# A change to a kernel

A Trainium2 kernel in raw Bass. Each change is traced through the code before it is run; then its result is given, and at the end why.

## The inputs

From the reference program:

~~~python
kernel_name = 'mk_seq_preln_d4_jaxref_r8_d91d40'
~~~

The reference program's inputs, by name, type and shape:

~~~text
L0_attn_x: float32 [4, 512, 128]
L0_attn_w_qkv: float32 [384, 128]
L0_attn_w_o: float32 [128, 128]
L0_ffn_q_node_w: float32 [15, 128]
L0_ffn_q_node_b: float32 [15]
L0_ffn_q_w1: float32 [16, 128, 64]
L0_ffn_q_b1: float32 [16, 64]
L0_ffn_q_w2: float32 [16, 64, 128]
L0_ffn_q_b2: float32 [16, 128]
L0_ffn_k_node_w: float32 [15, 128]
L0_ffn_k_node_b: float32 [15]
L0_ffn_k_w1: float32 [16, 128, 64]
L0_ffn_k_b1: float32 [16, 64]
L0_ffn_k_w2: float32 [16, 64, 128]
L0_ffn_k_b2: float32 [16, 128]
L0_ffn_v_node_w: float32 [15, 128]
L0_ffn_v_node_b: float32 [15]
L0_ffn_v_w1: float32 [16, 128, 64]
L0_ffn_v_b1: float32 [16, 64]
L0_ffn_v_w2: float32 [16, 64, 128]
L0_ffn_v_b2: float32 [16, 128]
L1_attn_Wq: float32 [128, 128]
L1_attn_Wk: float32 [128, 128]
L1_attn_Wv: float32 [128, 128]
L1_attn_Wout: float32 [128, 128]
L1_attn_bout: float32 [128]
L1_ffn_router_w: float32 [128, 16]
L1_ffn_router_b: float32 [16]
L1_ffn_w_gate: float32 [16, 128, 176]
L1_ffn_w_up: float32 [16, 128, 176]
L1_ffn_w_down: float32 [16, 176, 128]
L1_ffn_sw_gate: float32 [128, 176]
L1_ffn_sw_up: float32 [128, 176]
L1_ffn_sw_down: float32 [176, 128]
L2_attn_in_proj_w: float32 [256, 128]
L2_attn_conv_w: float32 [128, 1, 4]
L2_attn_conv_b: float32 [128]
L2_attn_x_proj_w: float32 [33, 128]
L2_attn_dt_proj_w: float32 [128, 1]
L2_attn_dt_proj_b: float32 [128]
L2_attn_A_log: float32 [128, 16]
L2_attn_out_proj_w: float32 [128, 128]
L2_ffn_Wg: float32 [128, 8]
L2_ffn_W1: float32 [8, 128, 256]
L2_ffn_W2: float32 [8, 128, 256]
L2_ffn_W3: float32 [8, 256, 128]
L3_attn_W_in: float32 [128, 128]
L3_attn_b_in: float32 [128]
L3_attn_W_gx: float32 [128, 128]
L3_attn_b_gx: float32 [128]
L3_attn_W_ga: float32 [128, 128]
L3_attn_b_ga: float32 [128]
L3_attn_a_param: float32 [128]
L3_attn_W_out: float32 [128, 128]
L3_attn_b_out: float32 [128]
L3_ffn_weight: float32 [8, 128, 128]
L3_ffn_bias: float32 [8, 128]
L3_ffn_router_weight: float32 [8, 128]
L3_ffn_router_bias: float32 [8]
~~~

## The kernel

This version passes the check below. Parts that the changes do not touch are left out, as marked.

~~~python
from contextlib import ExitStack
import numpy as np
import concourse.bass as bass
from concourse import mybir
F32 = mybir.dt.float32
BF16 = mybir.dt.bfloat16
U32 = mybir.dt.uint32
ALU = mybir.AluOpType
ACT = mybir.ActivationFunctionType
AX = mybir.AxisListType
P = 128
D = 128
NB, S = 4, 512
# ... lines 14 to 34 left out
NSTATE, DCONV = 16, 4
# ... lines 36 to 67 left out
    before = np.triu(np.ones((P, P), np.float32), 1)
# ... lines 69 to 74 left out
def build(nc, a, out):
    with ExitStack() as ctx:
# ... lines 77 to 80 left out
        def sem(name):
            if name not in held:
                held[name] = ctx.enter_context(nc.semaphore(name))
            return held[name]
# ... lines 85 to 88 left out
        sumrow, before, iota = sb("sumrow", [P, 4]), sb("before", [P, P], BF16), sb("iota", [P, 16])
# ... lines 90 to 122 left out
        a_neg = sb("a_neg", [P, NSTATE])
# ... lines 124 to 145 left out
        part_r, part_b = view(14336, S)[0:2 * NSTATE], view(14848, S // 2, BF16)[0:2 * NSTATE]
# ... lines 147 to 149 left out
        probsT0 = view(6656, TT * S).rearrange("p (k s) -> p k s", k=TT)
        gates = view(8704, S // 2, BF16)
        leaf = view(8960, S)
        token_sum, value_sum, attn0 = (sb(n, [P, NB]) for n in ("token_sum", "value_sum", "attn0"))
        expT = view(0, 4096).rearrange("p (r j s) -> p r j s", r=2, j=4)
        qparts = view(9856, 768, BF16).rearrange("p (i s) -> p i s", i=PARTS)
        kparts = view(10624, 768, BF16).rearrange("p (i s) -> p i s", i=PARTS)
        qrem, krem = view(11392, S), view(11904, S)
        vT1, vtok = view(6656, S), view(7168, S).rearrange("p (t h d) -> p t h d", t=TT, h=HEADS)
        headmax = view(7680, 2 * TT * 4).rearrange("p (r t j) -> p r t j", r=2, t=TT)
        maxrem = view(7712, 2 * TT * 4).rearrange("p (r t j) -> p r t j", r=2, t=TT)
        maxparts = view(7744, TT * PARTS * 4, BF16).rearrange("p (r t i j) -> p r t i j", r=2, t=TT, i=PARTS)
        sum_inv = view(7792, TT * 4).rearrange("p (t j) -> p t j", t=TT)
        max_rows = view(7808, S, BF16).rearrange("p (r s) -> p r s", r=2)
        head_raw, head_out = view(8320, S), view(8832, S)
        inv_rows = view(9344, S).rearrange("p (t j c) -> p t j c", t=TT, j=4)
        gact0 = view(0, 2 * S).rearrange("p (r s) -> p r s", r=2)
        prod0 = view(2048, 2 * S).rearrange("p (r s) -> p r s", r=2)
        hid0 = view(4096, 2 * S).rearrange("p (r s) -> p r s", r=2)
        def by_expert(at):
            return view(at, NT * E1).rearrange("p (t e) -> p t e", t=NT)
        def by_choice(n, dt=F32):
            return view(5632 + n * K1 * NT, K1 * NT, dt).rearrange("p (k t) -> p k t", k=K1)
        prob1, first1, second1, place_first, place_second = (by_expert(4096 + 256 * n) for n in range(5))
        top1 = view(5376, NT * 8).rearrange("p (t k) -> p t k", t=NT)
        top1_at = view(5504, NT * 8, U32).rearrange("p (t k) -> p t k", t=NT)
        expert_at, place, beyond, base, scatter_f, gather_f, pair_weight = (by_choice(n) for n in range(7))
        scatter_at, gather_at = by_choice(7, U32), by_choice(8, U32)
        peak1, sum1, sum1_inv = (view(5920 + NT * n, NT) for n in range(3))
        chosen1 = view(6016, NT * E1 // 2, BF16).rearrange("p (t e) -> p t e", t=NT)
        h_rows = view(6208, NT * D).rearrange("p (t d) -> p t d", t=NT)
        gathered = view(6208, 2 * NT * D).rearrange("p (t k d) -> p t k d", t=NT, k=K1)
        shared_act0, shared_act1, shared_hid0, shared_hid1 = (view(8256 + S * n, S) for n in range(4))
        x_in = view(10304, 2 * PT * D).rearrange("p (r t d) -> p r t d", r=2, t=PT)
        xT_in = view(11584, 2 * P).rearrange("p (r t) -> p r t", r=2)
        gate_act = view(11840, 2 * F1).rearrange("p (r f) -> p r f", r=2)
        hid_rows = view(12192, 4 * P).rearrange("p (r f) -> p r f", r=2)
        hidT = view(0, 4 * P).rearrange("p (r f t) -> p r f t", r=2, f=2)
        y_rows = view(512, 2 * PT * D).rearrange("p (r t d) -> p r t d", r=2, t=PT)
        zeros = view(10240, 2560)
        def batches(at):
            return view(at, NB * S).rearrange("p (b s) -> p b s", b=NB)
        def ring(at, n):
# ... lines 193 to 200 stand in the diff
        weight_parts = view(6208, NT * KSTACK // 2, BF16).rearrange("p (t n) -> p t n", t=NT)
        sel3 = batches(8192)
        RP = 4
        picked = ring(512, RP)
        q_bounce = nc.dram_tensor("q_bounce", [HEADS, PARTS, DH, S], BF16, kind="Internal").ap()
        k_bounce = nc.dram_tensor("k_bounce", [HEADS, PARTS, DH, S], BF16, kind="Internal").ap()
        expert_in = nc.dram_tensor("expert_in", [E1 * CAP, D], F32, kind="Internal").ap()
        expert_out = nc.dram_tensor("expert_out", [E1 * CAP, D], F32, kind="Internal").ap()
        x_ready, ln_done = sem("x_ready"), sem("ln_done")
        GTILES = 4 * TT
        STACKS, BOUNCES = 16 * PARTS * (1 + PARTS), 16 * 2 * PARTS
        stacked, max_stacked = ([sem(f"{n}{g}") for g in range(GROUPS)] for n in ("stacked", "max_stacked"))
        PAIR_LOADS = 16 * 5
        gathered_sem, x_loaded, y_stored = ([sem(f"{n}{g}") for g in range(m)] for n, m in
                                            (("gathered", NB), ("x_loaded", 2), ("y_stored", 2)))
        ATTN0, FFN0, ATTN1, FFN1, ATTN2, FFN2, ATTN3, FFN3 = range(8)
        def x_before(stage):
            return NB * (stage + 1)
        def outs_before(stage):
            return NB * (FFN0, FFN1, ATTN2, ATTN3).index(stage)
        setup = sem("setup")
        SETUP = ("eye_b", "hid1", "logits1", "chosen1", "places1", "dt_rep", "a_neg", "xpad", "parts2", "gap2", "apar", "apar_8",
                 "apar_16", "parts3")
        def run_tiles(engine, steps):
            per = 2 * PT
            def turn_of(u, begin):
                for c in range(per):
                    for k, step in enumerate(steps):
                        if step is None:
                            continue
                        if c >= k:
                            step(u, c - k, per * u + c - k, begin)
                        elif not begin:
                            step(u - 1, per + c - k, per * (u - 1) + per + c - k, False)
            turn_of(0, True)
            with engine.Fori(1, E1 // 4) as u:
                turn_of(u, False)
            last = E1 // 4 - 1
            for c in range(len(steps) - 1):
                for k, step in enumerate(steps):
                    if step is not None and k > c:
                        step(last, per + c - k, per * last + per + c - k, False)
        block = ctx.enter_context(nc.Block())
        @block.sync
        def _(sp):
# ... lines 246 to 290 left out
            load("attn2_loaded", a_neg[:], a["L2_attn_A_log"])
# ... lines 292 to 362 left out
            sp.wait_ge(sem("scattered"), 16 * K1 * NT)
            for q in range(2):
                load_tokens(q)
            for q in range(2, NPAIR + 2):
                if q < NPAIR:
                    sp.wait_ge(sem("xT1_ready"), PT * (q - 1))
                    load_tokens(q)
                    sp.wait_ge(sem("hid1_ready"), PT * (q - 1))
                    load_gate_up(q)
                sp.wait_ge(sem("y1_ready"), PT * (q - 1))
                if q < NPAIR:
                    load_down(q)
                sp.dma_start(pair_out[q - 2], y_rows[:, q % 2]).then_inc(y_stored[q % 2], 16)
            orr = out.rearrange("(t p) d -> p t d", p=P)
            for b in range(NB):
                sp.wait_ge(sem("out_rows"), b + 1)
                sp.dma_start(orr[:, b * TT:(b + 1) * TT, :], rows[:, b * TT:(b + 1) * TT, :]).then_inc(sem("stored"), 16)
            sp.wait_ge(sem("stored"), 16 * NB)
        @block.gpsimd
        def _(pool):
            clears = [(wraw, 0.0), (b2[:], 0.0), (node_b[:], 0.0), (eps[:], EPS), (one[:], 1.0), (woT[:], 0.0),
                      (zeros, 0.0), (shared_down[:], 0.0), (down_[:], 0.0), (v32[:], 0.0), (qstack[64:P, :, :], 0.0), (kstack[64:96, :, :], 0.0),
                      (kstack[96:P, :, :], 1.0), (wparts[:], 0.0), (ones_b[:], 1.0), (bias3[:], 0.0), (router1_row[:], 0.0),
                      (router3_row[:], 0.0)]
            assert len(clears) == N_CLEARED - 1
            for n, (t, value) in enumerate(clears):
                if n >= 1:
                    pool.wait_ge(sem("cleared"), n)
                pool.memset(t, value).then_inc(sem("cleared"), 1)
            pool.wait_ge(sem("cleared"), N_CLEARED - 1)
            pool.memset(v32[:, :, :, DH], 1.0).then_inc(sem("cleared"), 1)
            pool.wait_ge(setup, SETUP.index("places1") + 1)
            pool.wait_ge(sem("h_rows_ready"), NB)
            pool.wait_ge(sem("table_cleared"), 32)
            for t in range(NT):
                for k in range(K1):
                    nc.gpsimd.indirect_dma_start(
                        out=expert_in, out_offset=bass.IndirectOffsetOnAxis(ap=scatter_at[:, k, t:t + 1], axis=0),
                        in_=h_rows[:, t, :], in_offset=None, bounds_check=E1 * CAP - 1, oob_is_err=False).then_inc(sem("scattered"), 16)
            for r in range(2):
                pool.wait_ge(y_stored[r], 16 * (NPAIR // 2))
            for t in range(NT):
                for k in range(K1):
# ... lines 406 to 420 stand in the diff
                return psum[:, n, 0:m]
            def mm(out_, w, r, start=True, stop=True, **kw):
                return nc.tensor.matmul(out_, w, r, start=start, stop=stop, **kw)
            def norm_steps(s):
                n = NB * s
                def subtract_mean(b):
                    pe.wait_ge(x_ready, n + b + 1)
                    if b >= 2:
                        pe.wait_ge(sem("ln_squared"), n + b - 1)
                    mm(bank(b % 2), center[:], x[:, b, :]).then_inc(sem("ln_centered"), 1)
                def variance(b):
                    pe.wait_ge(sem("ln_squared"), n + b + 1)
                    if b >= 2:
                        pe.wait_ge(sem("ln_std"), n + b - 1)
                    for t in range(TT):
                        m = mm(psum[:, 2 + b % 2, t:t + 1], squares[:, b % 2, t * P:(t + 1) * P], mean[:, 0:1],
                               skip_group_check=True)
                    m.then_inc(sem("ln_var"), 1)
                def spread_rstd(b):
                    pe.wait_ge(sem("ln_diag"), n + b + 1)
                    if b >= 2:
                        pe.wait_ge(ln_done, n + b - 1)
                    mm(bank(4 + b % 2), ones[:], diag[:, b % 2, :]).then_inc(sem("ln_spread"), 1)
                return subtract_mean, variance, spread_rstd
            def center_one(s, b, at):
                n = NB * s
                pe.wait_ge(x_ready, n + b + 1)
                if b >= 1:
                    pe.wait_ge(ln_done, n + b)
                mm(bank(at), center[:], x[:, b, :]).then_inc(sem("ln_centered"), 1)
            def variance_one(s, b, at):
                pe.wait_ge(sem("ln_squared"), NB * s + b + 1)
                for t in range(TT):
                    m = mm(psum[:, at, t:t + 1], squares_one[:, t * P:(t + 1) * P], mean[:, 0:1], skip_group_check=True)
                m.then_inc(sem("ln_var"), 1)
            def spread_one(s, b, at):
                pe.wait_ge(sem("ln_diag"), NB * s + b + 1)
                mm(bank(at), ones[:], diag_one).then_inc(sem("ln_spread"), 1)
            def layer_norm(s, beside={}):
                subtract_mean, variance, spread_rstd = norm_steps(s)
                if s == 0:
                    pe.wait_ge(sem("ln_consts"), 48)
                    pe.wait_ge(x_ready, NB)
# ... lines 464 to 509 left out
            def out_of(b, i):
                f, c = divmod(i, HCH)
# ... lines 512 to 529 left out
            def hidden_chunk(b, i):
                f, c = divmod(i, HCH)
# ... lines 532 to 597 left out
            def score_for_max(b, g, i, first, ring=2):
                j, t = divmod(i, TT)
# ... lines 600 to 602 left out
                if i >= ring or not first:
                    pe.wait_ge(sem("maxed"), n * GTILES + i - ring + 1)
                mm(bank(i % ring), qstack[0:96, 4 * g + j, t * P:(t + 1) * P], kstack[0:96, 4 * g + j, :]).then_inc(sem("scores1"), 1)
# ... lines 606 to 612 left out
            def score(b, g, i, first):
                kt, j = divmod(i, 4)
# ... lines 615 to 653 left out
            def attend_batch(b, first, last):
                for g in range(GROUPS):
# ... lines 656 to 658 left out
                    for kt in range(TT):
                        for j in range(4):
# ... lines 661 to 666 left out
                            elif j == 1 and not begin:
# ... lines 668 to 765 left out
            def tile(c):
                p, j = divmod(c, PT)
# ... lines 768 to 811 left out
                    m = nc.tensor.transpose(psum[:, 6 + b % 2, t * P:(t + 1) * P], gathered[:, b * TT + t, 0, :], eye[:])
                m.then_inc(sem("batch_out"), 1)
            def project_in(b):
                pe.wait_ge(ln_done, NB * ATTN2 + b + 1)
                mm(bank(b % 2), wT[:, WX2, :], h[:, b, :])
                mm(bank(2 + b % 2), wT[:, WZ2, :], h[:, b, :]).then_inc(sem("proj2_done"), 1)
            def convolve(b):
                pe.wait_ge(sem("xin_ready"), b + 1)
                if b >= 2:
                    pe.wait_ge(sem("xconv_ready"), b - 1)
                for k in range(DCONV):
                    m = mm(bank(4 + b % 2), conv_diag[:, k, :], xpad[:, b, k:k + S], k == 0, k == DCONV - 1)
                m.then_inc(sem("conv_ready"), 1)
            def state_inputs(b):
                pe.wait_ge(sem("xconv_ready"), b + 1)
                mm(bank(2 + b % 2), wT[:, WSSM, :], xconv[:, b, :])
                mm(bank(4 + b % 2), dt_rep[:], xconv[:, b, :]).then_inc(sem("ssm_done"), 1)
            turn_back(0)
            for b in range(NB + 1):
                if b < NB:
                    subtract_mean(b)
                if b >= 1:
                    project_in(b - 1)
                    convolve(b - 1)
                if b + 1 < NB:
                    turn_back(b + 1)
                if b < NB:
                    if b >= 2:
                        pe.wait_ge(sem("bc_parts"), b - 1)
                    variance(b)
                if b >= 1:
                    state_inputs(b - 1)
                if b < NB:
                    spread_rstd(b)
            pe.wait_ge(sem("bc_parts"), NB)
            def add_state(b, n):
                pe.wait_ge(sem("read_ready"), b * NSTATE + n + 1)
                mm(bank(6), eye[:], read[:, n % 2, :], n == 0, n == NSTATE - 1).then_inc(sem("y_added"), 1)
            def project_out(b):
                pe.wait_ge(sem("ygate_ready"), b + 1)
                mm(bank(7), wT[:, WOUT2, :], ygate[:]).then_inc(sem("batch_out"), 1)
            def spread_b(b, n):
                mm(bank(n % 2), pick[:, n, :], wparts[:, b, :]).then_inc(sem("b_done"), 1)
# ... lines 855 to 861 stand in the diff
                    mm(bank(2 + n % RC), pick[:, NSTATE + n, :], wparts[:, b, :]).then_inc(sem("c_done"), 1)
                    if n == RC and not begin:
                        project_out(b - 1)
                    if n >= RC:
                        add_state(b, n - RC)
                    elif not begin:
                        add_state(b - 1, NSTATE + n - RC)
            spread_b(0, 0)
            spread_b(0, 1)
            for b in range(NB):
                states(b, b == 0, b == NB - 1)
            for n in range(NSTATE - RC, NSTATE):
                add_state(NB - 1, n)
            project_out(NB - 1)
            stage_norm(FFN2)
            pe.wait_ge(sem("ffn2_loaded"), 64)
            score_tokens(wg2[:], E2, 6)
            NC = 2 * E2
            def up2(b, i):
                e, k = divmod(i, 2)
                s0 = 2 * (i % 2)
                mm(bank(s0), w1_2[:, e, k * P:(k + 1) * P], h[:, b, :])
                mm(bank(s0 + 1), w2_2[:, e, k * P:(k + 1) * P], h[:, b, :]).then_inc(sem("up2_done"), 1)
            for i in range(2):
                up2(0, i)
            turn_weights(1, 4)
            def down2(b, i):
                e, k = divmod(i, 2)
                pe.wait_ge(sem("hid2_ready"), b * NC + i + 1)
                m = mm(bank(7), w3_2[:, e, k, :], hid0[:, i % 2, :], i == 0, i == NC - 1)
                m.then_inc(sem("down2_done"), 1)
            def experts2(b, begin):
                for i in range(NC):
                    e, k = divmod(i, 2)
                    if i >= 2 or not begin:
                        pe.wait_ge(sem("gact2_ready"), b * NC + i - 1)
                        pe.wait_ge(sem("prod2_ready"), b * NC + i - 1)
                        up2(b, i)
                    if k == 0:
                        if e >= 2 or not begin:
                            pe.wait_ge(sem("hid2_ready"), b * NC + 2 * (e - 1))
                        mm(bank(4 + e % 2), pick[:, e, :], wparts[:, b, :]).then_inc(sem("weights_spread"), 1)
                    if i == 1 and not begin:
# ... lines 905 to 907 left out
                    elif not begin:
# ... lines 909 to 933 left out
            def experts3(b, begin):
                for e in range(E3):
# ... lines 936 to 944 left out
                    elif not begin:
# ... lines 946 to 957 left out
        def _(act):
            def bank(n, m=S):
                return psum[:, n, 0:m]
            def f(out_, in_, func, **kw):
                return nc.scalar.activation(out_, in_, func, **kw)
            def center_and_square(n, b):
# ... lines 964 to 966 left out
                f(centered[:, b, :], bank(b % 2), ACT.Copy)
# ... lines 968 to 971 left out
            def center_and_square_one(s, b, at):
                act.wait_ge(sem("ln_centered"), NB * s + b + 1)
                f(centered_one, bank(at), ACT.Copy)
# ... lines 975 to 986 left out
            for k in range(3):
                act.wait_ge(sem("w_turned"), k + 1)
                f(wT[:, 4 * k:4 * k + 4, :], bank(4 + k).rearrange("p (n d) -> p n d", n=4), ACT.Copy).then_inc(sem("wT_ready"), 1)
            layer_norm(ATTN0)
            act.wait_ge(sem("attn0_mm"), 1)
            f(value_sum[:], psum[:, 0, 0:NB], ACT.Copy).then_inc(sem("attn0_out"), 1)
            act.wait_ge(sem("attn0_mm"), 2)
            f(attn0[:], psum[:, 1, 0:NB], ACT.Copy).then_inc(sem("attn0_out"), 1)
# ... lines 995 to 997 left out
            def trees(b, last):
# ... lines 999 to 1001 left out
                for i in range(0, n_hid, 2):
                    t, c = divmod(i, HCH)
# ... lines 1004 to 1009 left out
                    if i in (HCH + 2, 2 * HCH + 2):
                        act.wait_ge(sem("tree_out"), b * 3 + t)
                        f((qT0, kT0)[t - 1], bank(2 + t), ACT.Copy).then_inc(sem("qkv0_ready"), 1)
# ... lines 1013 to 1015 left out
                f(v0, bank(5), ACT.Copy).then_inc(sem("qkv0_ready"), 1)
                def copy_turned(t):
                    act.wait_ge(sem("probs_turned0"), b * TT + t + 1)
                    f(probsT0[:, :, t * P:(t + 1) * P], bank((2, 6)[t % 2]).rearrange("p (k q) -> p k q", k=TT),
                      ACT.Copy).then_inc(sem("probsT0"), 1)
                for t in range(TT):
# ... lines 1022 to 1024 left out
                    f(probs0[:, t % 2, :], bank(t % 2), ACT.Exp, bias=small[:, 1, t:t + 1], scale=SCALE0,
# ... lines 1026 to 1032 left out
            def copy_vT(b):
                act.wait_ge(sem("qkv1_done"), 3 * b + 3)
                f(vT1, bank(6), ACT.Copy).then_inc(sem("vT_ready"), 1)
            def copy_max_rows(b, g):
# ... lines 1037 to 1040 left out
                f(max_rows[0:4 * PARTS, g % 2, :], psum[0:4 * PARTS, 6, :], ACT.Copy).then_inc(sem("max_rows_ready"), 1)
            def copy_heads(b, g):
# ... lines 1043 to 1046 left out
                f(head_raw, bank(4), ACT.Copy).then_inc(sem("head_raw_ready"), 1)
            def exp_batch(b, first, last):
                for g in range(GROUPS):
                    n = GROUPS * b + g
                    begin = first and g == 0
                    for kt in range(TT):
                        for j in range(4):
# ... lines 1054 to 1057 left out
                            f(expT[:, kt % 2, j, :], bank(2 + i % 2), ACT.Exp).then_inc(sem("exp1"), 1)
# ... lines 1059 to 1075 left out
            f(prob1, prob1, ACT.Exp).then_inc(sem("act_setup"), 1)
            for b in range(NB):
                act.wait_ge(sem("h_turned"), b + 1)
                f(h_rows[:, b * TT:(b + 1) * TT, :], bank(1 + b % 2).rearrange("p (t d) -> p t d", t=TT),
                  ACT.Copy).then_inc(sem("h_rows_ready"), 1)
# ... lines 1081 to 1086 left out
            def copy_in(u, c, n, begin):
                act.wait_ge(sem("x1_turned"), n + 1)
                if c >= 2 or not begin:
                    act.wait_ge(sem("up1_done"), n - 1)
                f(xT_in[:, c % 2, :], psum[:, c % 2, 0:P], ACT.Copy).then_inc(sem("xT1_ready"), 1)
            def gate(u, c, n, begin):
                act.wait_ge(sem("up1_done"), n + 1)
                if c >= 2 or not begin:
                    act.wait_ge(sem("hid1_ready"), n - 1)
                f(gate_act[:, c % 2, :], psum[:, 2 + c % 2, 0:F1], ACT.Silu).then_inc(sem("gate1_ready"), 1)
            def copy_out(u, c, n, begin):
                r = c // PT
                act.wait_ge(sem("y1_done"), n + 1)
                if c % PT == 0 and not begin:
                    act.wait_ge(y_stored[r], 16 * u)
                f(y_rows[:, r, c % PT, :], psum[:, 6 + c % 2, 0:D], ACT.Copy).then_inc(sem("y1_ready"), 1)
            run_tiles(act, (copy_in, gate, None, copy_out))
            act.wait_ge(sem("attn2_loaded"), 80)
            f(a_neg[:], a_neg[:], ACT.Exp).then_inc(sem("act_setup"), 1)
            act.wait_ge(setup, SETUP.index("a_neg") + 1)
            def conv_silu(b):
                act.wait_ge(sem("conv_ready"), b + 1)
                f(xconv[:, b, :], bank(4 + b % 2), ACT.Silu, bias=conv_b[:]).then_inc(sem("xconv_ready"), 1)
            def softplus(b):
                n = 3 * b
                for i in range(2):
                    act.wait_ge(sem("dtv_ready"), b + i + 1)
                    f(dtl[:, b + i, :], dtv[:, b + i, :], ACT.Abs).then_inc(sem("dtl_step"), 1)
                for i in range(2):
                    act.wait_ge(sem("dtl_step"), n + i + 1)
                    f(dtl[:, b + i, :], dtl[:, b + i, :], ACT.Exp, scale=-1.0).then_inc(sem("dtl_step"), 1)
                for i in range(2):
                    act.wait_ge(sem("dtl_step"), n + 2 + i + 1)
                    f(dtl[:, b + i, :], dtl[:, b + i, :], ACT.Ln, bias=one[:]).then_inc(sem("dtl_step"), 1)
            for b in range(NB + 1):
                if b < NB:
                    center_and_square(NB * ATTN2, b)
                if b >= 1:
                    act.wait_ge(sem("proj2_done"), b)
                    f(xpad[:, b - 1, DCONV - 1:], bank((b - 1) % 2), ACT.Copy).then_inc(sem("xin_ready"), 1)
                    f(zgate[:, b - 1, :], bank(2 + (b - 1) % 2), ACT.Silu).then_inc(sem("zgate_ready"), 1)
                    conv_silu(b - 1)
                if b < NB:
                    deviation(NB * ATTN2, b)
                if b == NB - 1:
# ... lines 1132 to 1155 stand in the diff
                    if k == 2:
                        f(sel3[0:E3, b, :], psum[0:E3, at + b, :], ACT.Copy)
                    f(wparts[:, b, :], psum[0:KSTACK, at + b, :], ACT.Copy).then_inc(sem("route_parts"), 1)
            layer_norm(FFN2)
            act.wait_ge(setup, SETUP.index("gap2") + 1)
            f(sum1, peak1, ACT.Exp).then_inc(sem("act_setup"), 1)
            copy_parts(1, 4)
            NC = 2 * E2
            with act.Fori(0, NB) as b:
                for i in range(NC):
                    act.wait_ge(sem("up2_done"), b * NC + i + 1)
                    if i >= 2:
                        act.wait_ge(sem("prod2_ready"), b * NC + i - 1)
                    f(gact0[:, i % 2, :], bank(2 * (i % 2)), ACT.Silu).then_inc(sem("gact2_ready"), 1)
            layer_norm(ATTN3)
            act.wait_ge(sem("attn3_loaded"), 16 * 9)
            f(a_par[:, 1:2], a_par[:, 0:1], ACT.Abs).then_inc(sem("act_setup"), 1)
            act.wait_ge(sem("act_setup"), 4)
            f(a_par[:, 1:2], a_par[:, 1:2], ACT.Exp, scale=-1.0).then_inc(sem("act_setup"), 1)
            act.wait_ge(sem("act_setup"), 5)
            f(a_par[:, 1:2], a_par[:, 1:2], ACT.Ln, bias=one[:]).then_inc(sem("act_setup"), 1)
            act.wait_ge(setup, SETUP.index("apar_16") + 1)
            for b in range(NB):
                act.wait_ge(sem("proj3_done"), b + 1)
                f(xw[:, b, :], bank(b), ACT.Identity, bias=b_3[:, W_IN:W_IN + 1]).then_inc(sem("xw_ready"), 1)
            for b in range(NB):
                act.wait_ge(sem("proj3_done"), NB + b + 1)
                f(gx[:, b, :], bank(4 + b % 2), ACT.Sigmoid, bias=b_3[:, W_GX:W_GX + 1]).then_inc(sem("gx_ready"), 1)
                f(ga[:, b, :], bank(6 + b % 2), ACT.Sigmoid, bias=b_3[:, W_GA:W_GA + 1]).then_inc(sem("ga_ready"), 1)
            for b in range(NB):
                act.wait_ge(sem("ga_ready"), b + 1)
                f(dec[:, b, :], ga[:, b, :], ACT.Exp, scale=a_par[:, 2:3])
                f(drv[:, b, :], ga[:, b, :], ACT.Exp, scale=a_par[:, 3:4]).then_inc(sem("drv_step"), 1)
            for b in range(NB):
                act.wait_ge(sem("drv_step"), b + 1)
                f(drv[:, b, :], drv[:, b, :], ACT.Sqrt, scale=-1.0, bias=one[:]).then_inc(sem("drv_ready"), 1)
            layer_norm(FFN3)
            copy_parts(2, 1)
            for b in range(NB):
                act.wait_ge(sem("x_turned"), NB + b + 1)
                f(rows[:, b * TT:(b + 1) * TT, :], bank(b).rearrange("p (t d) -> p t d", t=TT), ACT.Copy).then_inc(sem("out_rows"), 1)
        @block.vector
        def _(dve):
            v = nc.vector
            def bank(n, m=S):
                return psum[:, n, 0:m]
# ... lines 1202 to 1215 left out
            def spread_factors(n, b):
# ... lines 1217 to 1221 left out
                for t in range(TT):
                    m = v.tensor_scalar(diag[:, b % 2, t * P:(t + 1) * P], eye[:], ln_rstd_t[:, b, t:t + 1], None, ALU.mult)
                m.then_inc(sem("ln_diag"), 1)
            def normalize(n, b):
                dve.wait_ge(sem("ln_spread"), n + b + 1)
                v.tensor_tensor(h[:, b, :], centered[:, b, :], bank(4 + b % 2), ALU.mult).then_inc(ln_done, 1)
# ... lines 1228 to 1236 left out
            def spread_factors_one(s, b):
# ... lines 1238 to 1241 left out
                for t in range(TT):
                    m = v.tensor_scalar(diag_one[:, t * P:(t + 1) * P], eye[:], ln_rstd_t[:, b, t:t + 1], None, ALU.mult)
                m.then_inc(sem("ln_diag"), 1)
            def normalize_one(s, b, at):
                dve.wait_ge(sem("ln_spread"), NB * s + b + 1)
                v.tensor_tensor(h[:, b, :], centered_one, bank(at), ALU.mult).then_inc(ln_done, 1)
# ... lines 1248 to 1262 left out
            def cut(b, tag, src, scale, parts, rem):
                st = Steps(tag + "_step", b, PARTS)
                st.did(v.tensor_scalar(parts(0), src, scale, None, ALU.mult))
                st.then(lambda: v.scalar_tensor_tensor(rem, src, scale, parts(0), ALU.mult, ALU.subtract))
# ... lines 1267 to 1291 left out
            def relu(b, i):
                t, c = divmod(i, HCH)
# ... lines 1294 to 1297 left out
            def trees(b, last):
# ... lines 1299 to 1309 left out
                for t in range(TT):
# ... lines 1311 to 1313 left out
                    v.tensor_scalar(small[:, 1, t:t + 1], small[:, 0, t:t + 1], -SCALE0, None, ALU.mult).then_inc(sem("shift0"), 1)
# ... lines 1315 to 1319 left out
                    v.tensor_scalar(probs0[:, t % 2, :], probs0[:, t % 2, :], small[:, 3, t:t + 1], None, ALU.mult).then_inc(sem("probs0"), 1)
# ... lines 1321 to 1340 left out
            def maximum(b, g, i, ring=2):
                j, t = divmod(i, TT)
                dve.wait_ge(sem("scores1"), (GROUPS * b + g) * GTILES + i + 1)
                v.reduce_max(headmax[:, g % 2, t, j:j + 1], bank(i % ring), AX.X).then_inc(sem("maxed"), 1)
# ... lines 1345 to 1356 left out
            def divide_heads(b, g):
# ... lines 1358 to 1361 left out
                v.tensor_tensor(head_out, head_raw, bank(5), ALU.mult).then_inc(sem("head_out_ready"), 1)
# ... lines 1363 to 1446 left out
            st.then(lambda: v.tensor_tensor(prob1, prob1, each(sum1_inv, E1), ALU.mult))
# ... lines 1448 to 1454 left out
            for k in range(K1):
                st.did(v.tensor_tensor(pair_weight[:, k, :], top1[:, :, k], sum1_inv, ALU.mult))
            st.did(v.tensor_scalar(base, expert_at, float(CAP), None, ALU.mult))
            def shared_products(b):
                for n, (src, gates_, dst, rr) in enumerate(((5, shared_act0, shared_hid0, slice(0, P)),
# ... lines 1460 to 1464 left out
                    m = v.tensor_tensor(dst[rr], psum[rr, src, :], gates_[rr], ALU.mult)
# ... lines 1466 to 1471 left out
            for oh, dst in ((first1, place_first), (second1, place_second)):
                st.did(v.tensor_tensor(dst, scores1, oh, ALU.mult))
# ... lines 1474 to 1478 left out
            st.did(v.scalar_tensor_tensor(pair_weight, place, float(CAP), pair_weight, ALU.is_lt, ALU.mult))
            st.did(v.tensor_tensor(scatter_f, place, base, ALU.add))
            st.then(lambda: v.scalar_tensor_tensor(scatter_f, beyond, SKIP, scatter_f, ALU.mult, ALU.add))
# ... lines 1482 to 1488 left out
            def hidden_rows(u, c, n, begin):
# ... lines 1490 to 1492 left out
                v.tensor_tensor(hid_rows[:, c % 2, 0:F1], psum[:, 2 + c % 2, F1:2 * F1], gate_act[:, c % 2, :],
                                ALU.mult).then_inc(sem("hid1_ready"), 1)
# ... lines 1495 to 1500 left out
            def combine(b):
                dve.wait_ge(gathered_sem[b], 16 * K1 * TT)
                for t in range(b * TT, (b + 1) * TT):
                    m = v.tensor_scalar(gathered[:, t, 0, :], gathered[:, t, 0, :], pair_weight[:, 0, t:t + 1], None, ALU.mult)
                m.then_inc(sem("max_step"), 1)
                dve.wait_ge(sem("max_step"), NB * GROUPS * PARTS + b + 1)
                for t in range(b * TT, (b + 1) * TT):
                    m = v.scalar_tensor_tensor(gathered[:, t, 0, :], gathered[:, t, 1, :], pair_weight[:, 1, t:t + 1],
                                               gathered[:, t, 0, :], ALU.mult, ALU.add)
                m.then_inc(sem("combined"), 1)
            def add_routed(b):
                dve.wait_ge(sem("batch_out"), b + outs_before(FFN1) + 1)
                add_to_x(b, 6 + b % 2)
            dve.wait_ge(sem("wT_ready"), 3)
            v.tensor_scalar(dt_rep[:], ones[:], wT[:, WSSM, 2 * NSTATE:2 * NSTATE + 1], None, ALU.mult).then_inc(setup, 1)
            dve.wait_ge(sem("act_setup"), 2)
            v.tensor_scalar(a_neg[:], a_neg[:], -1.0, None, ALU.mult).then_inc(setup, 1)
            for k in range(DCONV):
                v.tensor_scalar(conv_diag[:, k, :], eye[:], conv_w[:, k:k + 1], None, ALU.mult)
            v.memset(xpad[:, :, 0:DCONV - 1], 0.0).then_inc(setup, 1)
            def state_inputs(b):
                dve.wait_ge(sem("ssm_done"), b + 1)
                v.tensor_scalar(dtv[:, b, :], bank(4 + b % 2), dt_w[:], dt_b[:], ALU.mult, ALU.add).then_inc(sem("dtv_ready"), 1)
                bcp = psum[0:2 * NSTATE, 2 + b % 2, :]
                st = Steps("k_step", b, 4, NB * PARTS)
                st.did(v.tensor_copy(wparts[0:32, b, :], bcp))
                st.then(lambda: v.tensor_tensor(part_r, bcp, wparts[0:32, b, :], ALU.subtract))
                st.then(lambda: v.tensor_copy(part_b, part_r))
                st.then(lambda: v.tensor_copy(wparts[32:64, b, :], part_b))
                st.end()
                v.tensor_tensor(wparts[64:96, b, :], part_r, part_b, ALU.subtract).then_inc(sem("bc_parts"), 1)
            combine(0)
            add_routed(0)
            def steps_taken(b):
                for i in range(2):
                    dve.wait_ge(sem("dtl_step"), 3 * b + 4 + i + 1)
                    dve.wait_ge(sem("dtv_ready"), b + i + 1)
                    v.scalar_tensor_tensor(dt[:, b + i, :], dtv[:, b + i, :], 0.0, dtl[:, b + i, :], ALU.max,
                                           ALU.add).then_inc(sem("dt_ready"), 1)
                for i in range(2):
                    dve.wait_ge(sem("dt_ready"), b + i + 1)
                    v.tensor_tensor(dtx[:, b + i, :], dt[:, b + i, :], xconv[:, b + i, :], ALU.mult).then_inc(sem("dtx_ready"), 1)
            for b in range(NB + 2):
                if b >= 2:
                    state_inputs(b - 2)
                if b + 1 < NB:
                    combine(b + 1)
                if b < NB:
                    spread_factors(NB * ATTN2, b)
                if b + 1 < NB:
                    add_routed(b + 1)
                if b < NB:
                    normalize(NB * ATTN2, b)
# ... lines 1554 to 1566 stand in the diff
                dve.wait_ge(sem("c_done"), i + 1)
                if n >= 2 or not begin:
                    dve.wait_ge(sem("y_added"), i - 1)
                dve.wait_ge(sem("scanned"), i + 1)
                v.tensor_tensor(read[:, n % 2, :], bank(2 + n % RC), state[:, n % RB, :], ALU.mult).then_inc(sem("read_ready"), 1)
            def gate_batch(b, begin):
                dve.wait_ge(sem("y_added"), b * NSTATE + NSTATE)
                dve.wait_ge(sem("zgate_ready"), NB)
                v.tensor_tensor(ygate[:], bank(6), zgate[:, b, :], ALU.mult).then_inc(sem("ygate_ready"), 1)
# ... lines 1576 to 1593 stand in the diff
            NC = 2 * E2
            dve.wait_ge(ln_done, NB * FFN2 + NB)
            v.memset(weight_parts, 0.0).then_inc(setup, 1)
            dve.wait_ge(sem("route_scored"), 2)
            st = Steps("q_step", 0, R2_STEPS, Q_STEPS + R1_STEPS)
            two_best(st, psum[:, 6, 0:NT * E2].rearrange("p (t e) -> p t e", t=NT), E2)
            v.tensor_tensor(peak1, top1[:, :, 1], top1[:, :, 0], ALU.subtract).then_inc(setup, 1)
            dve.wait_ge(sem("act_setup"), 3)
            st.did(v.tensor_scalar(sum1_inv, sum1, 1.0, None, ALU.add))
            st.then(lambda: v.reciprocal(pair_weight[:, 0, :], sum1_inv))
            st.then(lambda: v.tensor_tensor(pair_weight[:, 1, :], sum1, pair_weight[:, 0, :], ALU.mult))
            st.wait()
            for k, one_hot in enumerate((first1, second1)):
                st.did(v.tensor_tensor(one_hot[:, :, 0:E2], one_hot[:, :, 0:E2], each(pair_weight[:, k, :], E2), ALU.mult))
            st.then(lambda: v.tensor_tensor(weight2, first1[:, :, 0:E2], second1[:, :, 0:E2], ALU.add))
            dve.wait_ge(setup, SETUP.index("parts2") + 1)
            st.then(lambda: v.tensor_copy(weight_parts[:, :, 0:E2], weight2))
            st.then(lambda: v.tensor_tensor(weight_rem, weight2, weight_parts[:, :, 0:E2], ALU.subtract))
            st.then(lambda: v.tensor_copy(weight_parts[:, :, 32:32 + E2], weight_rem))
            st.wait()
            st.end()
            v.tensor_tensor(weight_parts[:, :, 64:64 + E2], weight_rem, weight_parts[:, :, 32:32 + E2],
                            ALU.subtract).then_inc(sem("route_weights"), 1)
            with dve.Fori(0, NB) as b:
                for i in range(NC):
                    e, k = divmod(i, 2)
                    s0, r = 2 * (i % 2), i % 2
                    dve.wait_ge(sem("gact2_ready"), b * NC + i + 1)
                    v.tensor_tensor(prod0[:, r, :], bank(s0 + 1), gact0[:, r, :], ALU.mult).then_inc(sem("prod2_ready"), 1)
                    dve.wait_ge(sem("weights_spread"), b * E2 + e + 1)
                    if i >= 2:
                        dve.wait_ge(sem("down2_done"), b * NC + i - 1)
                    dve.wait_ge(sem("prod2_ready"), b * NC + i + 1)
                    v.tensor_tensor(hid0[:, r, :], bank(4 + e % 2), prod0[:, r, :], ALU.mult).then_inc(sem("hid2_ready"), 1)
                dve.wait_ge(sem("down2_done"), b * NC + NC)
                add_to_x(b, 7)
            layer_norm(ATTN3)
            dve.wait_ge(sem("act_setup"), 6)
            v.scalar_tensor_tensor(a_par[:, 1:2], a_par[:, 0:1], 0.0, a_par[:, 1:2], ALU.max, ALU.add).then_inc(setup, 1)
            dve.wait_ge(setup, SETUP.index("apar") + 1)
            v.tensor_scalar(a_par[:, 2:3], a_par[:, 1:2], -8.0, None, ALU.mult).then_inc(setup, 1)
            v.tensor_scalar(a_par[:, 3:4], a_par[:, 1:2], -16.0, None, ALU.mult).then_inc(setup, 1)
            for b in range(NB):
                dve.wait_ge(sem("gx_ready"), b + 1)
                v.tensor_tensor(gx[:, b, :], gx[:, b, :], xw[:, b, :], ALU.mult).then_inc(sem("max_step"), 1)
            for b in range(NB):
                dve.wait_ge(sem("max_step"), MAX_STEPS + NB)
                dve.wait_ge(sem("drv_ready"), b + 1)
                v.tensor_tensor(gx[:, b, :], gx[:, b, :], drv[:, b, :], ALU.mult).then_inc(sem("max_step"), 1)
                dve.wait_ge(sem("max_step"), MAX_STEPS + NB + b + 1)
                v.tensor_tensor_scan(st3[:, b, :], dec[:, b, :], gx[:, b, :], 0.0, ALU.mult, ALU.add).then_inc(sem("state3_ready"), 1)
# ... lines 1645 to 1659 left out
            def pick_experts(b, begin):
                for e in range(E3):
# ... lines 1662 to 1664 left out
                    v.tensor_tensor(picked[:, e % RP, :], h[:, b, :], bank(3 + e % RP), ALU.mult).then_inc(sem("picked_ready"), 1)
# ... lines 1666 to 1684 left out
~~~

## The check

Each version is built for the chip and then run in the instruction-level simulator with its race detector on. The run must end, and the outputs must be finite and agree with the reference within bounds. A version can fail by a data race, a semaphore race, a deadlock, NaN or inf, wrong values, a read of memory that it has not written, or a refusal by the build. The simulator fills memory that was never written with NaN and refuses most reads of bytes that still belong to an earlier tile. The race detector takes semaphore waits and drains, with what follows from them, as order. Queue order serves between TensorE's matmuls and transposes, except in the row-tile case below; on another engine it does not order a compute instruction's write after an earlier compute instruction's read, whatever the distance. It also counts as data races, when nothing orders them, two engines on one PSUM bank and 32-partition quadrant, reads included; two matmuls from different row tiles of one tiling mode into one bank and quadrant; and two Pool instructions in which different Q7 cores both read or both write the same 16 partitions, the cores being counted from each operand's start partition. A wait on an engine's compute instruction covers its earlier compute instructions. Most reads of SBUF or PSUM bytes last written under another tensor's name are refused, padding included.

## Change 1, to the kernel above

~~~diff
--- before.py
+++ after.py
@@ -193,8 +193,8 @@
             return view(at, n * S).rearrange("p (r s) -> p r s", r=n)
         dt, dtx, zgate = (batches(NB * S * n) for n in range(3))
         xconv, dtl, dtv = batches(6144), batches(10240), batches(12288)
-        RB, RC, RD = 4, 2, 2
-        drive, bcast_b, state = (ring(6144 + RB * S * n, RB) for n in range(3))
+        RB, RC = 4, 4
+        drive, decay, state = (ring(6144 + RB * S * n, RB) for n in range(3))
         read = ring(6144 + 3 * RB * S, 2)
         xw, gx, ga, dec, drv, st3 = (batches(NB * S * n) for n in range(6))
         weight2, weight_rem = (view(at, NT * E2).rearrange("p (t e) -> p t e", t=NT) for at in (5120, 5248))
@@ -406,15 +406,6 @@
                     nc.gpsimd.indirect_dma_start(
                         out=gathered[:, t, k, :], out_offset=None, in_=expert_out,
                         in_offset=bass.IndirectOffsetOnAxis(ap=gather_at[:, k, t:t + 1], axis=0)).then_inc(gathered_sem[t // TT], 16)
-            def drive_states(b, begin):
-                for n in range(NSTATE):
-                    pool.wait_ge(sem("b_spread"), b * NSTATE + n + 1)
-                    if n >= RB or not begin:
-                        pool.wait_ge(sem("scanned"), b * NSTATE + n - RB + 1)
-                    nc.gpsimd.tensor_tensor(drive[:, n % RB, :], dtx[:, b, :], bcast_b[:, n % RB, :], ALU.mult).then_inc(sem("drive_ready"), 1)
-            pool.wait_ge(sem("dtx_ready"), NB)
-            for b in range(NB):
-                drive_states(b, b == 0)
         @block.tensor
         def _(pe):
             def bank(n, m=S):
@@ -855,7 +846,7 @@
             def states(b, begin, last):
                 for n in range(NSTATE):
                     if n + 2 < NSTATE or not last:
-                        pe.wait_ge(sem("b_spread"), b * NSTATE + n + 1)
+                        pe.wait_ge(sem("drive_ready"), b * NSTATE + n + 1)
                         spread_b(*((b, n + 2) if n + 2 < NSTATE else (b + 1, n + 2 - NSTATE)))
                     if n >= RC or not begin:
                         pe.wait_ge(sem("read_ready"), b * NSTATE + n - RC + 1)
@@ -1132,24 +1123,13 @@
                     softplus(0)
             softplus(NB - 2)
             act.wait_ge(sem("dtx_ready"), NB)
-            def take_b(b, n, begin):
-                act.wait_ge(sem("b_done"), b * NSTATE + n + 1)
-                if n >= RB or not begin:
-                    act.wait_ge(sem("drive_ready"), b * NSTATE + n - RB + 1)
-                f(bcast_b[:, n % RB, :], bank(n % 2), ACT.Copy).then_inc(sem("b_spread"), 1)
-            def states(b, begin, last):
+            def decays(b, begin):
                 for n in range(NSTATE):
-                    if n + 2 < NSTATE:
-                        take_b(b, n + 2, begin)
-                    elif not last:
-                        take_b(b + 1, n + 2 - NSTATE, False)
-                    if n >= RD or not begin:
-                        act.wait_ge(sem("scanned"), b * NSTATE + n - RD + 1)
-                    f(bank(4 + n % RD), dt[:, b, :], ACT.Exp, scale=a_neg[:, n:n + 1]).then_inc(sem("decay_ready"), 1)
-            take_b(0, 0, True)
-            take_b(0, 1, True)
-            for b in range(NB):
-                states(b, b == 0, b == NB - 1)
+                    if n >= RB or not begin:
+                        act.wait_ge(sem("scanned"), b * NSTATE + n - RB + 1)
+                    f(decay[:, n % RB, :], dt[:, b, :], ACT.Exp, scale=a_neg[:, n:n + 1]).then_inc(sem("decay_ready"), 1)
+            for b in range(NB):
+                decays(b, b == 0)
             def copy_parts(k, at):
                 for b in range(NB):
                     act.wait_ge(sem("route_weights_turned"), NB * (k - 1) + b + 1)
@@ -1554,13 +1534,17 @@
                 if b == NB:
                     steps_taken(0)
             steps_taken(NB - 2)
+            def drive_in(b, n):
+                i = b * NSTATE + n
+                dve.wait_ge(sem("b_done"), i + 1)
+                v.tensor_tensor(drive[:, n % RB, :], bank(n % 2), dtx[:, b, :], ALU.mult).then_inc(sem("drive_ready"), 1)
             def scan(b, n, begin):
                 i = b * NSTATE + n
                 dve.wait_ge(sem("decay_ready"), i + 1)
                 dve.wait_ge(sem("drive_ready"), i + 1)
                 if n >= RB or not begin:
                     dve.wait_ge(sem("read_ready"), i - RB + 1)
-                v.tensor_tensor_scan(state[:, n % RB, :], bank(4 + n % RD), drive[:, n % RB, :], 0.0,
+                v.tensor_tensor_scan(state[:, n % RB, :], decay[:, n % RB, :], drive[:, n % RB, :], 0.0,
                                      ALU.mult, ALU.add).then_inc(sem("scanned"), 1)
             def read_state(b, n, begin):
                 i = b * NSTATE + n
@@ -1576,18 +1560,19 @@
             def add_batch(b):
                 dve.wait_ge(sem("batch_out"), b + outs_before(ATTN2) + 1)
                 add_to_x(b, 7)
-            def states(b, begin):
-                for n in range(NSTATE + 1):
-                    if n == 2 and not begin:
-                        gate_batch(b - 1, False)
-                    if n < NSTATE:
-                        scan(b, n, begin)
-                    if n >= 1:
-                        read_state(b, n - 1, begin)
-                    if n == 2 * RC and not begin:
-                        add_batch(b - 1)
-            for b in range(NB):
-                states(b, b == 0)
+            drive_in(0, 0)
+            for i in range(NB * NSTATE + 1):
+                b, n = divmod(i, NSTATE)
+                if n == RC - 1 and b >= 1:
+                    gate_batch(b - 1, False)
+                if i + 1 < NB * NSTATE:
+                    drive_in(*divmod(i + 1, NSTATE))
+                if i < NB * NSTATE:
+                    scan(b, n, b == 0)
+                if i >= 1:
+                    read_state(*divmod(i - 1, NSTATE), i <= NSTATE)
+                if n == 2 * RC and b >= 1:
+                    add_batch(b - 1)
             gate_batch(NB - 1, False)
             add_batch(NB - 1)
             layer_norm(FFN2)
~~~

### Trace

1. Hunks in order.
 - Rings: RD goes, RC becomes 4, and `bcast_b` becomes `decay` at words 8192 to 10240.
 - Pool: `drive_states` and its `dtx_ready` wait go.
 - PE: `states` waits on `drive_ready` instead of `b_spread` before `spread_b`. RC=4 moves C matmuls to banks 2 to 5 and delays `add_state` by 4.
 - ACT: `take_b` goes, and the decays are written to the SBUF ring `decay`.
 - DVE: new `drive_in` reads bank n%2 and `dtx` and writes `drive`; `scan` reads `decay`.
 - DVE loop: flattened over i = 0..64, with the gate at n==3 and `add_batch` at n==8.

2. Addresses. S=512, RB=4: drive is 6144–8192, decay 8192–10240, state 10240–12288, read 12288–13312. Total space is unchanged. drive overlays `xconv`, state overlays `dtl`, read overlays `dtv`, and decay overlays the old `gathered` (6208–10304) for t of batches 2 and 3. First writes into each need checking.

3. Operand legality. `drive_in` takes one PSUM input, one SBUF input and an F32 SBUF output on VectorE. The scan now has two SBUF inputs, both starting at partition 0. ACT writes F32 SBUF. Nothing is illegal, and Pool no longer competes for the shared port.

4. Is `dtx` ready for `drive_in(0,0)`, now that Pool's wait has gone? The Trainium skill says the VectorE drain does not make a same-engine read-after-write safe. `dve.wait_ge(sem("b_done"), 1)` leads to PE's `spread_b(0, 0)`, issued after `pe.wait_ge(sem("bc_parts"), NB)`. The fourth `bc_parts` comes from `state_inputs(3)` at loop trip b=5, while `steps_taken(0)` ran at b=4. So dtx[0] and dtx[1] are complete. dtx[2] is first read at i=32; earlier `drive_ready` waits in `scan` cover all DVE instructions before the first `drive_in`, `steps_taken(2)` included.

5. Does `drive_in` overwrite `xconv` too soon? Slots 0 and 1 are xconv[0] and xconv[1]. Their DVE readers are in `steps_taken(0)`, covered as in step 4, and their PE readers precede the spread. Slot 2 is written by drive_in(0,2) in trip 1, after scan(0) waited `decay_ready` 1. ACT issues that only after `act.wait_ge(sem("dtx_ready"), NB)`, so the reads of xconv[2] and [3] have finished. Slot 3 follows later. Closed.

6. Does ACT write `decay` too early, having lost its `b_done` wait? `dtx_ready` 4 comes from DVE after state_inputs(3), which waited `ssm_done` 4. PE incremented that after turn_back(3), the last printed reader of `gathered`. The DVE combine writes are earlier too. Slots are reused under `scanned` >= i-3, so scan(i-4) has completed: at i=4 the wait is 1, at i=16 it is 13, at i=63 it is 60.

7. drive ring, write after read on one engine. In trip i, drive_in(i+1) writes the slot scan(i-3) read. In trip i-1, read_state(i-2) waited `scanned` >= i-1, covering scan(i-2) and earlier. At i=3, drive_in(4) writes slot 0; read_state(1) in trip 2 waited `scanned` 2. At i=62, drive_in(63) follows read_state(60) with `scanned` 61, beyond scan(59). The order is real. The scan's read of drive has `drive_ready` i+1. State slots keep `read_ready` i-3.

8. Banks 0 and 1. spread(i+2) overwrites the bank drive_in(i) read, after `drive_ready` i+1. The batch end stays even: spread for (b+1,0) goes to bank 0 at n=14. First spreads have no local wait, but earlier ACT reads were ordered by `xin_ready` in `convolve` and `xconv_ready`.

9. Banks 4 and 5 are new for C. C(2) and C(3) have no `read_ready` wait. Earlier readers are conv_silu (PE waited `xconv_ready`), `normalize`, and the `dtv` read in `state_inputs`; the DVE ones precede `bc_parts` 4. ACT no longer writes there. Reuse: C(i) waits `read_ready` i-3, so read_state(i-4) is done; at i=4 the wait is 1. read_state reads `bank(2 + n % RC)`, the same mapping. The Trainium skill calls same bank and quadrant access by two engines a collision, and each pair here is ordered.

10. Deadlock over the `read` ring? read_state(i) waits `y_added` i-1, so add_state(i-2), at PE step i+2. That step needs `drive_ready` i+3, from drive_in(i+2), issued in trip i+1 before read_state(i). Its `b_done` i+3 comes at PE step i. PE step i+2 also needs `read_ready` i-1, from read_state(i-2), already issued. For i=2: PE step 4 needs `drive_ready` 5; drive_in(4) is in trip 3, ahead of read_state(2). It advances.

11. Batch turn. gate_batch(b-1) at n=3 needs `y_added` 16b. add_state(b-1,15) is at PE step 16b+3, needing `drive_ready` 16b+4 (trip 16b+2) and `read_ready` 16b (trip 16b). Both precede the gate. At step 16b+4 PE waits `drive_ready` 16b+5, issued just after the gate in the same trip. project_out(b-1) then waits `ygate_ready` b, and only afterwards does add_state(b,0) overwrite bank 6, so the gate's read is ordered. add_batch at n=8 finds `batch_out` from step 16b+4.

12. Bank 7 and `ygate`. project_out(b) follows gate_batch(b), issued after add_batch(b-1) read bank 7; its completion covers that read. gate_batch(b) writes `ygate` after add_batch(b-1) waited for project_out(b-1). Both close.

13. Tail. i=64 gives b=4, n=0: no drive, no scan, only read_state(63), with begin False. `i <= NSTATE` marks reads 0..15 as begin, matching b==0. PE's trailing range adds n=12..15; read_state(62) needs `y_added` 61, from add_state(60), whose `read_ready` 61 is already due. gate_batch(3) gets `y_added` 64. PE emits 64 spreads and 64 C's, matching 64 drives.

14. After the stage: PE's norm follows project_out(3), so all DVE reads of banks 0 to 5 are done. ACT's norm waits on `ln_centered`, which PE raises after that. Lines of `stage_norm` are left out, but its entry is ordered by `ygate_ready` 4. No printed line still uses `b_spread`, RD or `bcast_b`.

15. Weighing: the riskiest new access is drive_in(0,0), reading dtx and overwriting xconv without its own `dtx_ready` wait; `pe.wait_ge(sem("bc_parts"), NB)` ahead of `b_done` closes it. The arithmetic, dtx times spread B, is the same product as before. No fault survives, so the forecast is that the version passes.

Verdict before the run: it passes the check (chance of passing: 93 in 100).

### Result

The version passed the check. It also gave the right result on a Trainium2 chip.

## Why change 1 passed

A near version deadlocked:

~~~text
DeadlockException: Deadlock detected!
simulate(): machine quiescent with 52 timeline(s) still parked — deadlock:
  core 0 I-3561: parked on SemWait { wait: SyncWait { sync_type: semaphore, id: 206, ant_name: Some("drive_ready"), wait_mode: sem_ge_imm, wait_value: Some(18), wait_reg: None }, receive_overhead_ns: 29 }
  core 0 I-471: parked on SemWait { wait: SyncWait { sync_type: semaphore, id: 141, ant_name: Some("out_rows"), wait_mode: sem_ge_imm, wait_value: Some(1), wait_reg: None }, receive_overhead_ns: 0 }
[cut]
~~~

From that version to this one:

~~~diff
--- before.py
+++ after.py
@@ -1561,21 +1561,17 @@
                 dve.wait_ge(sem("batch_out"), b + outs_before(ATTN2) + 1)
                 add_to_x(b, 7)
-            def states(b, begin):
-                for n in range(NSTATE + 1):
-                    if n == 2 and not begin:
-                        gate_batch(b - 1, False)
-                    if n < NSTATE:
-                        if n + 1 < NSTATE:
-                            drive_in(b, n + 1)
-                        elif b + 1 < NB:
-                            drive_in(b + 1, 0)
-                        scan(b, n, begin)
-                    if n >= 1:
-                        read_state(b, n - 1, begin)
-                    if n == 2 * RC and not begin:
-                        add_batch(b - 1)
             drive_in(0, 0)
-            for b in range(NB):
-                states(b, b == 0)
+            for i in range(NB * NSTATE + 1):
+                b, n = divmod(i, NSTATE)
+                if n == RC - 1 and b >= 1:
+                    gate_batch(b - 1, False)
+                if i + 1 < NB * NSTATE:
+                    drive_in(*divmod(i + 1, NSTATE))
+                if i < NB * NSTATE:
+                    scan(b, n, b == 0)
+                if i >= 1:
+                    read_state(*divmod(i - 1, NSTATE), i <= NSTATE)
+                if n == 2 * RC and b >= 1:
+                    add_batch(b - 1)
             gate_batch(NB - 1, False)
             add_batch(NB - 1)
~~~

The easiest break is the ring of waits between TensorE and VectorE where one batch turns into the next. `read_state(i)` waits `y_added` i-1, that is `add_state(i-2)`. With RC=4 that sits at PE step i+2, behind `pe.wait_ge(sem("drive_ready"), b * NSTATE + n + 1)`, value i+3. So `drive_in(i+2)` must stand before `read_state(i)` in VectorE's program.

The flattened loop keeps this: trip 16 runs `drive_in(*divmod(i + 1, NSTATE))`, which is `drive_in(17)`, then the scan, then `read_state(15)`.

The near version's trip n=16 had no `drive_in`. `read_state(0, 15)` waited `y_added` 14, from `add_state(0, 13)` at PE step 17. That step needs `drive_ready` 18, which `drive_in(1, 1)` would raise only in the next call. The message shows exactly `drive_ready` 18 parked, likely this PE wait; it does not name VectorE's side. The `out_rows` wait is downstream.

The near version also held its gate at n == 2, before `drive_in(1, 3)`. The gate's `y_added` 16 comes from PE step 19, which needs `drive_ready` 20, so it would have blocked there too (not run past the first stop). `if n == RC - 1 and b >= 1:` moves the gate behind that drive. The rule comes from the code: a wait is satisfiable only if its increments do not depend on instructions behind it.

The trace in hindsight. The forecast was right. Steps 10 and 11 decided it: they set `drive_in(i+2)` before `read_state(i)`, and `drive_ready` 16b+4 before the gate, the two orders that the near version lacks. Step 15 instead ranked the `dtx` read as riskiest; the near run points at the batch turn.

Step 2 is false in "for t of batches 2 and 3": with 256 words a tile from 6208, tile 7 of batch 1 fills 8000 to 8256, so `decay` also covers its last 64 words. Step 6's ordering covers that tile as well, so the verdict stands.

The pass settles the ring order in the simulator. Step 14 rested on left-out `stage_norm` lines, and step 6 on `turn_back`, whose `def` line is left out.

To carry over. When a producer moves onto the engine that also consumes its result and a ring is deepened, check at each loop boundary that every in-order engine issues the instruction its partner needs before its own wait on that partner.
